# A change to a kernel

A Trainium2 kernel in raw Bass. Each change is traced through the code before it is run; then its result is given, and at the end why.

## The inputs

From the reference program:

~~~python
kernel_name = 'mk_dlrm_tower_d1_rec_r8_f53d0b'
~~~

The reference program's inputs, by name, type and shape:

~~~text
dense_ctx: float32 [2048, 16]
ids: int32 [2048, 40]
tbl_0: float32 [12500, 32]
tbl_1: float32 [1000, 32]
tbl_2: float32 [12500, 32]
tbl_3: float32 [12500, 32]
tbl_4: float32 [1250, 32]
tbl_5: float32 [1250, 32]
tbl_6: float32 [12500, 32]
tbl_7: float32 [1250, 32]
tbl_8: float32 [12500, 32]
tbl_9: float32 [1000, 32]
tbl_10: float32 [12500, 32]
tbl_11: float32 [125000, 32]
tbl_12: float32 [125000, 32]
tbl_13: float32 [125000, 32]
tbl_14: float32 [1000, 32]
tbl_15: float32 [1250, 32]
tbl_16: float32 [1250, 32]
tbl_17: float32 [1250, 32]
tbl_18: float32 [1250, 32]
tbl_19: float32 [1000, 32]
tbl_20: float32 [125000, 32]
tbl_21: float32 [125000, 32]
tbl_22: float32 [12500, 32]
tbl_23: float32 [125000, 32]
tbl_24: float32 [1000, 32]
tbl_25: float32 [12500, 32]
tbl_26: float32 [1000, 32]
tbl_27: float32 [1250, 32]
tbl_28: float32 [12500, 32]
tbl_29: float32 [1000, 32]
tbl_30: float32 [12500, 32]
tbl_31: float32 [1000, 32]
tbl_32: float32 [1000, 32]
tbl_33: float32 [12500, 32]
tbl_34: float32 [12500, 32]
tbl_35: float32 [1000, 32]
tbl_36: float32 [1250, 32]
tbl_37: float32 [12500, 32]
tbl_38: float32 [1250, 32]
tbl_39: float32 [1000, 32]
W_top1: float32 [796, 512]
b_top1: float32 [512]
W_top2: float32 [512, 256]
b_top2: float32 [256]
W_top3: float32 [256, 1]
L0_rec_W: float32 [780, 32, 32]
~~~

## The kernel

This version passes the check below.

~~~python
import numpy as np
import concourse.bass as bass
from concourse import mybir
from contextlib import ExitStack
FP32 = mybir.dt.float32
FP32R = mybir.dt.float32r
INT32 = mybir.dt.int32
ALU = mybir.AluOpType
ACT = mybir.ActivationFunctionType
P = 128
BATCH, FIELDS, DIM = 2048, 40, 32
DENSE, HID1, HID2 = 16, 512, 256
PAIRS = FIELDS * (FIELDS - 1) // 2
HALVES = 2
TB = HALVES * P
TILES = BATCH // TB
PER = P // DIM
STAGES = FIELDS // PER
LEFTS = FIELDS - 1
GROUPS = [(c, m) for c in range(STAGES) for m in range(c + 1)]
NG = len(GROUPS)
GROUPS_BEFORE = [c * (c + 1) // 2 for c in range(STAGES + 1)]
Z_SLOTS = P // (PER * PER)
Z_BLOCKS = -(-NG // Z_SLOTS)
SCRATCH = 4096
PROD_SLOTS = 3
TURNS = 3
def lefts(c, m):
    return [i for i in range(PER * m, PER * m + PER) if i < PER * c + PER - 1]
def first_stage(i):
    return (i + 1) // PER
def chunk_at(i, c):
    return sum(STAGES - first_stage(x) for x in range(i)) + c - first_stage(i)
CHUNKS = chunk_at(LEFTS - 1, STAGES - 1) + 1
def pair(i, j):
    return i * FIELDS - i * (i + 1) // 2 + j - i - 1
def new_lefts(c):
    return [i for i in range(PER * c - 1, PER * c + PER - 1) if i >= 0]
PE_BATCHES = 4
BATCH_ORDER = [0, 4, 5, 1, 6, 2, 7, 3, 8, 9]
def pieces(c):
    width = STAGES - c
    parts = -(-width // PER)
    cuts = [width * x // parts for x in range(parts + 1)]
    return [(i, a, b - a) for i in new_lefts(c) for a, b in zip(cuts, cuts[1:])]
PIECES = [(c, *piece) for c in range(PE_BATCHES) for piece in pieces(c)]
PIECES_TO = [sum(x[0] <= c for x in PIECES) for c in range(PE_BATCHES)]
def jobs_of(first, last):
    jobs = {k: [] for k in range(NG)}
    if first:
        for p, (c, *_) in enumerate(PIECES[PIECES_TO[0]:], PIECES_TO[0]):
            at = (p - PIECES_TO[c - 1]) * c // len(pieces(c))
            jobs[GROUPS_BEFORE[c - 1] + at].append(("piece", p, 0))
    for c in range(1, STAGES if last else STAGES + 1):
        for x in range(TURNS):
            m = min(c - 1, x + 1) if c < STAGES else STAGES - 1 - TURNS + x
            jobs[GROUPS_BEFORE[c - 1] + m].append(("turn", c, x))
    for t in range(Z_BLOCKS - 1):
        for m in range(HID1 // P):
            jobs[Z_SLOTS * (t + 1) + 3 + m].append(("hid1", t, m))
    if not first:
        for m in range(HID1 // P):
            jobs[2 + m].append(("hid1", Z_BLOCKS - 1, m))
        for k, job in ((14, ("hid2", 0, 0)), (15, ("hid2", 0, 1)), (19, ("hid2", 1, 0)),
                       (20, ("hid2", 1, 1)), (25, ("out", 0, 0))):
            jobs[k].append(job)
    return jobs
JOBS = {(first, last): jobs_of(first, last) for first, last in ((True, False), (False, False), (False, True))}
TAIL = HID2 // P + 1
def z_rows():
    rows = np.full((P, Z_BLOCKS), PAIRS + DENSE, np.int32)
    for k, (c, m) in enumerate(GROUPS):
        for i in lefts(c, m):
            for s in range(PER):
                if PER * c + s > i:
                    rows[P // PER * (i % PER) + PER * (k % Z_SLOTS) + s, k // Z_SLOTS] = pair(i, PER * c + s)
    for d in range(DENSE):
        rows[P // PER * (d // PER) + PER * (Z_SLOTS - 1) + d % PER, Z_BLOCKS - 1] = PAIRS + d
    return rows
def constants():
    ones = np.zeros((P, Z_SLOTS, P // PER), np.float32)
    for p in range(P):
        for r in range(Z_SLOTS):
            ones[p, r, PER * r + p // DIM] = 1.0
    copy2 = np.zeros((PER, DIM, PER + 2, DIM), np.float32)
    for e in range(DIM):
        copy2[:, e, 2:4, e] = 1.0
    return {"ident": np.eye(P, dtype=np.float32), "ones": ones, "z_rows": z_rows(),
            "copy2": copy2.reshape(P, (PER + 2) * DIM)}
def dlrm_tower_kernel(nc, ids, tables, dense, w_pairs, w_top1, b_top1, w_top2, b_top2, w_top3,
                      ident_in, ones_in, z_rows_in, copy2_in, out):
    ids_v = ids.rearrange("(t h p) f -> p t h f", p=P, h=HALVES)
    dense_v = dense.rearrange("(t h p) (a d) -> t h p a d", p=P, h=HALVES, a=PER)
    out_v = out.rearrange("(t b) o -> t o b", b=TB)
    w2_v = w_top2.rearrange("(t p) n -> p t n", p=P)
    w_v = w_pairs.rearrange("k e f -> e k f")
    ctx = ExitStack()
    with ctx:
        def sb(name, shape, dt=FP32):
            return ctx.enter_context(nc.sbuf_tensor(name, shape, dt))
        def pb(name, shape):
            return ctx.enter_context(nc.psum_tensor(name, shape, FP32))
        def sem(name):
            return ctx.enter_context(nc.semaphore(name))
        w_split = sb("w_split", [P, CHUNKS, P], FP32R)
        w1 = sb("w1", [P, Z_BLOCKS, HID1])
        w3 = sb("w3", [P, HID2 // P])
        b1 = sb("b1", [P, HID1 // P])
        b2 = sb("b2", [P, HID2 // P])
        ident = sb("ident_sb", [P, P])
        ones = sb("ones_sb", [P, Z_SLOTS, P // PER])
        rows_sb = sb("rows_sb", [P, Z_BLOCKS], INT32)
        ids_all = sb("ids_all", [P, TILES, HALVES, FIELDS], INT32)
        wide = (STAGES * P, (STAGES - PE_BATCHES) * P, (STAGES - PE_BATCHES - 1) * P)
        with nc.sbuf_tensor("w_raw0", [P, wide[0]], FP32) as raw0:
            pass
        w_lo0 = sb("w_lo0", [P, wide[0]], FP32R)
        w_raw = [raw0] + [sb(f"w_raw{x}", [P, wide[x]]) for x in (1, 2)]
        with nc.sbuf_tensor("w_hi0", [P, wide[0]], FP32R) as hi0:
            pass
        h2_y = sb("h2_y", [P, wide[0]])
        w_hi = [hi0] + [sb(f"w_hi{x}", [P, wide[x]], FP32R) for x in (1, 2)]
        copy2 = sb("copy2_sb", [P, (PER + 2) * DIM], FP32R)
        ids_now = sb("ids_now", [P, HALVES, FIELDS], INT32)
        rows = sb("rows", [P, STAGES, HALVES, PER * DIM])
        hilo = sb("hilo", [P, 2, HALVES * PER, 2, 2, DIM], FP32R)
        stack = sb("stack", [P, LEFTS, TB], FP32R)
        right = sb("right", [P, 2, TB])
        prod = sb("prod", [P, PROD_SLOTS, PER, TB])
        dense_pad = sb("dense_pad", [P, HALVES, PER, P // PER])
        z = sb("z", [P, 2, TB])
        h1 = w_raw[0][:, 0:HID1 // P * TB].rearrange("p (m b) -> p m b", b=TB)
        h2 = h2_y[:, 0:HID2 // P * TB].rearrange("p (m b) -> p m b", b=TB)
        y = h2_y[0:1, HID2 // P * TB:HID2 // P * TB + TB]
        w2 = [w_raw[1 + x][:, 0:2 * HID2].rearrange("p (t n) -> p t n", n=HID2) for x in range(2)]
        copy2_raw = prod[:, 0, 0, 0:(PER + 2) * DIM]
        t_ps = [pb(f"t_ps{s}", [P, PER, TB]) for s in range(2)]
        z_ps = pb("z_ps", [P, 2, TB])
        h1_ps = pb("h1_ps", [P, HID1 // P, TB])
        piece_ps = [h1_ps[:, 2 * x:2 * x + 2, :].rearrange("p m b -> p (m b)") for x in range(2)]
        aux_ps = pb("aux_ps", [P, 2, TB])
        ids_loaded = sem("ids_loaded")
        consts_loaded = sem("consts_loaded")
        mlp_loaded = sem("mlp_loaded")
        rows_loaded = sem("rows_loaded")
        w1_zeroed = sem("w1_zeroed")
        w1_loaded = sem("w1_loaded")
        raw_zeroed = sem("raw_zeroed")
        dense_zeroed = sem("dense_zeroed")
        dense_loaded = sem("dense_loaded")
        copy2_loaded = sem("copy2_loaded")
        copy2_ready = sem("copy2_ready")
        raw_loaded = [sem(f"raw_loaded{x}") for x in range(3)]
        lo_placed = [None] + [sem(f"lo_placed{x}") for x in (1, 2)]
        hi_placed = [None] + [sem(f"hi_placed{x}") for x in (1, 2)]
        piece_filled = sem("piece_filled")
        piece_taken = sem("piece_taken")
        w_hi_made = sem("w_hi_made")
        w_lo_made = sem("w_lo_made")
        ids_copied = sem("ids_copied")
        stages_begun = sem("stages_begun")
        gathered = [sem(f"gathered{c}") for c in range(STAGES)]
        hi_ready = sem("hi_ready")
        hilo_ready = sem("hilo_ready")
        turned = sem("turned")
        turn_taken = sem("turn_taken")
        t_ready = sem("t_ready")
        prod_ready = sem("prod_ready")
        prod_used = sem("prod_used")
        z_whole = sem("z_whole")
        z_taken = sem("z_taken")
        z_used = sem("z_used")
        h1_taken = sem("h1_taken")
        tail_filled = sem("tail_filled")
        tail_taken = sem("tail_taken")
        y_free = sem("y_free")
        y_stored = sem("y_stored")
        block = ctx.enter_context(nc.Block())
        CONSTS, MLP_LOADS = 2, 5
        STAGE_INC = 16 * PER * HALVES
        STAGE_TURNS = STAGES * TURNS
        def slot(c):
            return 0 if c < PE_BATCHES else 1 + (c - PE_BATCHES) % 2
        def before(c):
            return [x for x in range(c) if slot(x) == slot(c)]
        def batch(c):
            for i in new_lefts(c):
                q = i + 1 - PER * c
                yield i, q, slice(q * DIM, (q + 1) * DIM)
        def raw_loads(c):
            return sum(16 * len(new_lefts(x)) for x in before(c) + [c])
        def placed(c):
            return 2 * raw_loads(c)
        def made(c):
            return BATCH_ORDER.index(c) + 1
        @block.sync
        def _(sp):
            sp.dma_start(ids_all[:, :, :, :], ids_v).then_inc(ids_loaded, 16)
            def load_batch(c):
                for i, q, at in batch(c):
                    sp.dma_start(
                        w_raw[slot(c)][at, q * DIM:(STAGES - c) * P].rearrange("e (k f) -> e k f", f=DIM),
                        w_v[:, pair(i, i + 1):pair(i, i + 1) + FIELDS - 1 - i, :],
                    ).then_inc(raw_loaded[slot(c)], 16)
            def place_batch(c):
                sp.wait_ge(w_lo_made, made(c))
                for part, of, to in ((1, w_raw[slot(c)][:, :], lo_placed),
                                     (0, w_hi[slot(c)][:, :].bitcast(FP32), hi_placed)):
                    for i, _, at in batch(c):
                        for q in (2 * part, 2 * part + 1):
                            sp.dma_start(w_split[q * DIM:(q + 1) * DIM, chunk_at(i, c):
                                                 chunk_at(i, STAGES - 1) + 1, :].bitcast(FP32),
                                         of[at, 0:(STAGES - c) * P].rearrange("p (c x) -> p c x", x=P),
                                         ).then_inc(to[slot(c)], 16)
            def load_dense(n):
                for h in range(HALVES):
                    sp.dma_start(dense_pad[:, h, :, P // PER - PER:P // PER],
                                 dense_v[n, h]).then_inc(dense_loaded, 16)
            sp.wait_ge(raw_zeroed, 1)
            load_batch(0)
            load_batch(PE_BATCHES)
            load_batch(PE_BATCHES + 1)
            sp.wait_ge(dense_zeroed, 1)
            load_dense(0)
            for c in range(PE_BATCHES, STAGES):
                place_batch(c)
                if c - PE_BATCHES + 1 < PE_BATCHES:
                    sp.wait_ge(raw_zeroed, 2 + c - PE_BATCHES)
                    load_batch(c - PE_BATCHES + 1)
                if c + 2 < STAGES:
                    sp.wait_ge(lo_placed[slot(c)], placed(c))
                    load_batch(c + 2)
            for x, c in enumerate((STAGES - 2, STAGES - 1)):
                sp.wait_ge(lo_placed[slot(c)], placed(c))
                sp.dma_start(w2[slot(c) - 1], w2_v[:, 2 * (slot(c) - 1):2 * slot(c), :]).then_inc(mlp_loaded, 16)
            with sp.Fori(1, TILES) as n:
                sp.wait_ge(z_whole, n)
                load_dense(n)
                sp.wait_ge(tail_taken, n * TAIL)
                sp.dma_start(out_v[n - 1], y).then_inc(y_stored, 16)
                sp.wait_ge(y_stored, n * 16)
                sp.sem_inc(y_free, 1)
            sp.wait_ge(tail_taken, TILES * TAIL)
            sp.dma_start(out_v[TILES - 1], y).then_inc(y_stored, 16)
            sp.wait_ge(y_stored, 16 * TILES)
        @block.gpsimd
        def _(pool):
            pool.wait_ge(ids_loaded, 16)
            def copy_ids(n, half):
                fields = slice(half * FIELDS // 2, (half + 1) * FIELDS // 2)
                nc.gpsimd.tensor_copy(ids_now[:, :, fields], ids_all[:, n, :, fields]).then_inc(ids_copied, 1)
                pool.wait_ge(ids_copied, n * 2 + half + 1)
            def tile(n, first):
                for c in range(STAGES):
                    if c in (0, 2):
                        half = c // 2
                        if not first:
                            for x in range(half * STAGES // 2, (half + 1) * STAGES // 2):
                                pool.wait_ge(gathered[x], n * STAGE_INC)
                        copy_ids(n, half)
                    if not first:
                        pool.wait_ge(turned, n * STAGE_TURNS + TURNS * (c + 1) - STAGE_TURNS)
                    pool.sem_inc(stages_begun, 1)
                    for f in range(PER):
                        for h in range(HALVES):
                            field = PER * c + f
                            nc.gpsimd.indirect_dma_start(
                                rows[:, c, h, f * DIM:(f + 1) * DIM], None, tables[field],
                                bass.IndirectOffsetOnAxis(ap=ids_now[:, h, field:field + 1], axis=0),
                            ).then_inc(gathered[c], 16)
                    if first and c == 2:
                        pool.wait_ge(rows_loaded, 16)
                        pool.wait_ge(w1_zeroed, 1)
                        for t in range(Z_BLOCKS):
                            nc.gpsimd.indirect_dma_start(
                                w1[:, t, :], None, w_top1,
                                bass.IndirectOffsetOnAxis(ap=rows_sb[:, t:t + 1], axis=0),
                                bounds_check=PAIRS + DENSE - 1, oob_is_err=False,
                            ).then_inc(w1_loaded, 16)
            tile(0, True)
            with pool.Fori(1, TILES) as n:
                tile(n, False)
        @block.scalar
        def _(act):
            act.dma_start(ident[:, :], ident_in).then_inc(consts_loaded, 16)
            act.dma_start(ones[:, :, :], ones_in).then_inc(consts_loaded, 16)
            act.dma_start(copy2_raw, copy2_in).then_inc(copy2_loaded, 16)
            act.dma_start(rows_sb[:, :], z_rows_in).then_inc(rows_loaded, 16)
            def load_mlp():
                with nc.allow_non_contiguous_dma(reason="a few columns of 128 values"):
                    act.dma_start(w3[:, :], w_top3.rearrange("(t p) o -> p (t o)", p=P)).then_inc(mlp_loaded, 16)
                    act.dma_start(b1[:, :], b_top1.rearrange("(t p) -> p t", p=P)).then_inc(mlp_loaded, 16)
                    act.dma_start(b2[:, :], b_top2.rearrange("(t p) -> p t", p=P)).then_inc(mlp_loaded, 16)
            def weights_hi(c):
                act.wait_ge(raw_loaded[slot(c)], raw_loads(c))
                if slot(c) and before(c):
                    act.wait_ge(hi_placed[slot(c)], placed(before(c)[-1]))
                cols = slice(0, (STAGES - c) * P)
                nc.scalar.activation(w_hi[slot(c)][:, cols], w_raw[slot(c)][:, cols],
                                     ACT.Copy).then_inc(w_hi_made, 1)
            def take_piece(p):
                c, i, first, chunks = PIECES[p]
                at = chunk_at(i, c) + first
                act.wait_ge(piece_filled, p + 1)
                nc.scalar.activation(w_split[:, at:at + chunks, :].rearrange("p c x -> p (c x)"),
                                     piece_ps[p % 2][:, 0:chunks * P], ACT.Copy).then_inc(piece_taken, 1)
            def rows_hi(n, c, fresh):
                act.wait_ge(gathered[c % STAGES], n * STAGE_INC + STAGE_INC * (1 + c // STAGES))
                if not fresh:
                    act.wait_ge(turned, n * STAGE_TURNS + TURNS * (c - 1))
                src = rows[:, c % STAGES].rearrange("p h (f e) -> p (h f) e", e=DIM)
                nc.scalar.activation(hilo[:, c % 2, :, :, 0, :],
                                     src.unsqueeze(2).to_broadcast([P, HALVES * PER, 2, DIM]),
                                     ACT.Copy).then_inc(hi_ready, 1)
            def take_turn(n, c, x, fresh):
                act.wait_ge(turned, n * STAGE_TURNS + TURNS * c + x + 1)
                if x < TURNS - 1:
                    i = PER * (c % STAGES) + 2 * x
                    wide = min(2, LEFTS - i)
                    nc.scalar.activation(stack[:, i:i + wide, :], aux_ps[:, 0:wide, :],
                                         ACT.Copy).then_inc(turn_taken, 1)
                else:
                    if not fresh:
                        act.wait_ge(prod_ready, n * NG + (GROUPS_BEFORE[c - 1] if c else
                                                          GROUPS_BEFORE[STAGES - 1] - NG))
                    nc.scalar.activation(right[:, c % 2, :], aux_ps[:, 0, :],
                                         ACT.Copy).then_inc(turn_taken, 1)
            def take_z(n, first, t):
                if t < Z_BLOCKS - 1:
                    act.wait_ge(prod_used, n * NG + Z_SLOTS * (t + 1))
                else:
                    act.wait_ge(z_whole, n + 1)
                if t >= 2:
                    act.wait_ge(z_used, n * Z_BLOCKS + t - 1)
                elif not first:
                    act.wait_ge(z_used, n * Z_BLOCKS)
                nc.scalar.activation(z[:, t % 2, :], z_ps[:, 0, :], ACT.Copy).then_inc(z_taken, 1)
            def take_h1(n):
                act.wait_ge(z_used, n * Z_BLOCKS)
                for m in range(HID1 // P):
                    last = nc.scalar.activation(h1[:, m, :], h1_ps[:, m, :], ACT.Relu, bias=b1[:, m:m + 1])
                last.then_inc(h1_taken, 1)
            def take_tail(n, kind, m):
                act.wait_ge(tail_filled, n * TAIL + (m + 1 if kind == "hid2" else TAIL) - TAIL)
                if kind == "hid2":
                    nc.scalar.activation(h2[:, m, :], aux_ps[:, 0, :], ACT.Relu,
                                         bias=b2[:, m:m + 1]).then_inc(tail_taken, 1)
                else:
                    act.wait_ge(y_free, n)
                    nc.scalar.activation(y, aux_ps[0:1, 0, :], ACT.Copy).then_inc(tail_taken, 1)
            def tile(n, first, last):
                if not first:
                    take_z(n - 1, False, Z_BLOCKS - 1)
                for k, (c, m) in enumerate(GROUPS):
                    if first and m == 0 and c + 1 < PE_BATCHES:
                        weights_hi(c + 1)
                    if m == 0 and not (last and c == STAGES - 1):
                        rows_hi(n, c + 1, fresh=first and c == 0)
                    for kind, x, y_ in JOBS[first, last][k]:
                        if kind == "piece":
                            take_piece(x)
                        elif kind == "turn":
                            take_turn(n, x, y_, fresh=first and x == 1)
                        elif kind == "hid1" and x == Z_BLOCKS - 1 and y_ == HID1 // P - 1:
                            take_h1(n)
                        elif kind == "out" or (kind == "hid2" and y_ == 1):
                            take_tail(n, kind, x)
                    if k > 0 and k % Z_SLOTS == 0:
                        take_z(n, first, k // Z_SLOTS - 1)
                    if first and m == 0 and PE_BATCHES + 2 + c < STAGES:
                        weights_hi(PE_BATCHES + 2 + c)
            act.wait_ge(copy2_loaded, 16)
            nc.scalar.activation(copy2[:, :], copy2_raw, ACT.Copy).then_inc(copy2_ready, 1)
            weights_hi(0)
            weights_hi(PE_BATCHES)
            for p in range(PIECES_TO[0]):
                take_piece(p)
            weights_hi(PE_BATCHES + 1)
            rows_hi(0, 0, fresh=True)
            load_mlp()
            for x in range(TURNS):
                take_turn(0, 0, x, fresh=True)
            tile(0, True, False)
            act.wait_ge(mlp_loaded, 16 * MLP_LOADS)
            with act.Fori(1, TILES - 1) as n:
                tile(n, False, False)
            tile(TILES - 1, False, True)
            take_z(TILES - 1, False, Z_BLOCKS - 1)
            take_h1(TILES)
            for kind, m in [("hid2", m) for m in range(HID2 // P)] + [("out", 0)]:
                take_tail(TILES, kind, m)
        @block.vector
        def _(dve):
            nc.vector.memset(w_raw[0][0:DIM, P:STAGES * P], 0.0)
            for x in range(3):
                last = nc.vector.memset(w_raw[x][:, 0:P], 0.0)
            last.then_inc(raw_zeroed, 1)
            nc.vector.memset(dense_pad[:, :, :, :], 0.0).then_inc(dense_zeroed, 1)
            dve.sem_inc(y_free, 1)
            def zero_again(c):
                dve.wait_ge(piece_filled, PIECES_TO[c - 1])
                nc.vector.memset(w_raw[0][:, 0:P], 0.0).then_inc(raw_zeroed, 1)
            def weights_lo(c):
                dve.wait_ge(w_hi_made, made(c))
                cols = slice(0, (STAGES - c) * P)
                raw = w_raw[slot(c)][:, cols]
                nc.vector.tensor_tensor(w_lo0[:, cols] if c < PE_BATCHES else raw, raw,
                                        w_hi[slot(c)][:, cols].bitcast(FP32),
                                        ALU.subtract).then_inc(w_lo_made, 1)
            def rows_lo(n, c):
                dve.wait_ge(hi_ready, n * STAGES + c + 1)
                src = rows[:, c % STAGES].rearrange("p h (f e) -> p (h f) e", e=DIM)
                nc.vector.tensor_tensor(hilo[:, c % 2, :, :, 1, :],
                                        src.unsqueeze(2).to_broadcast([P, HALVES * PER, 2, DIM]),
                                        hilo[:, c % 2, :, :, 0, :].bitcast(FP32),
                                        ALU.subtract).then_inc(hilo_ready, 1)
            def tile(n, first, last):
                for k, (c, m) in enumerate(GROUPS):
                    if m == 0:
                        dve.wait_ge(turn_taken, n * STAGE_TURNS + TURNS * (c + 1))
                    g = len(lefts(c, m))
                    dve.wait_ge(t_ready, n * NG + k + 1)
                    if k >= PROD_SLOTS:
                        dve.wait_ge(prod_used, n * NG + k + 1 - PROD_SLOTS)
                    elif k == 0 and not first:
                        dve.wait_ge(prod_used, n * NG)
                    nc.vector.tensor_tensor(
                        prod[:, k % PROD_SLOTS, 0:g, :], t_ps[k % 2][:, 0:g, :],
                        right[:, c % 2, :].unsqueeze(1).to_broadcast([P, g, TB]),
                        ALU.mult).then_inc(prod_ready, 1)
                    if first and m == 0 and c + 1 < PE_BATCHES:
                        weights_lo(c + 1)
                    if m == 0 and not (last and c == STAGES - 1):
                        rows_lo(n, c + 1)
                    if first and m == 0 and PE_BATCHES + 2 + c < STAGES:
                        weights_lo(PE_BATCHES + 2 + c)
                    if first and m == c and c + 2 < PE_BATCHES:
                        zero_again(c + 2)
            weights_lo(0)
            weights_lo(PE_BATCHES)
            weights_lo(PE_BATCHES + 1)
            rows_lo(0, 0)
            zero_again(1)
            nc.vector.memset(w1[:, :, :], 0.0).then_inc(w1_zeroed, 1)
            tile(0, True, False)
            with dve.Fori(1, TILES - 1) as n:
                tile(n, False, False)
            tile(TILES - 1, False, True)
        @block.tensor
        def _(pe):
            def fill_piece(p):
                c, i, first, chunks = PIECES[p]
                q = i + 1 - PER * c
                at, cols = slice(q * DIM, (q + 1) * DIM), slice(first * P, (first + chunks) * P)
                if p == 0 or PIECES[p - 1][0] != c:
                    pe.wait_ge(w_lo_made, made(c))
                if p >= 2:
                    pe.wait_ge(piece_taken, p - 1)
                to = piece_ps[p % 2][:, 0:chunks * P]
                nc.tensor.matmul(to, copy2[at, 2 * DIM:(PER + 2) * DIM], w_hi[0][at, cols],
                                 start=True, stop=False, tile_position=(q * DIM, 0))
                nc.tensor.matmul(to, copy2[at, 0:P], w_lo0[at, cols],
                                 start=False, stop=True, tile_position=(q * DIM, 0),
                                 ).then_inc(piece_filled, 1)
            def transform(n, first, k):
                c, m = GROUPS[k]
                if m == 0:
                    pe.wait_ge(turn_taken, n * STAGE_TURNS + TURNS * c + TURNS - 1)
                    if first:
                        if c < PE_BATCHES:
                            pe.wait_ge(piece_taken, PIECES_TO[c])
                        else:
                            pe.wait_ge(lo_placed[slot(c)], placed(c))
                            pe.wait_ge(hi_placed[slot(c)], placed(c))
                if k >= 2:
                    pe.wait_ge(prod_ready, n * NG + k - 1)
                elif not first:
                    pe.wait_ge(prod_ready, n * NG)
                for i in lefts(c, m):
                    last = nc.tensor.matmul(t_ps[k % 2][:, i % PER, :], w_split[:, chunk_at(i, c), :],
                                            stack[:, i, :], start=True, stop=True)
                last.then_inc(t_ready, 1)
            def sum_products(n, first, k):
                c, m = GROUPS[k]
                t, z_slot = divmod(k, Z_SLOTS)
                pe.wait_ge(prod_ready, n * NG + k + 1)
                if z_slot == 0 and not (first and t == 0):
                    pe.wait_ge(z_taken, n * Z_BLOCKS + t)
                in_block = range(Z_SLOTS * t, min(Z_SLOTS * t + Z_SLOTS, NG))
                for i in lefts(c, m):
                    a = i % PER
                    at = [x for x in in_block if len(lefts(*GROUPS[x])) > a]
                    last = nc.tensor.matmul(
                        z_ps[a * DIM:(a + 1) * DIM, 0, :], ones[:, z_slot, :], prod[:, k % PROD_SLOTS, a, :],
                        start=(k == at[0]), stop=(k == at[-1] and t < Z_BLOCKS - 1),
                        tile_position=(0, a * DIM))
                last.then_inc(prod_used, 1)
            def add_dense(n):
                pe.wait_ge(dense_loaded, n * 16 * HALVES + 16 * HALVES)
                for h in range(HALVES):
                    for a in range(PER):
                        last = nc.tensor.matmul(
                            z_ps[a * DIM:(a + 1) * DIM, 0, h * P:(h + 1) * P],
                            dense_pad[:, h, a, :], ident[:, :], start=False, stop=(h == HALVES - 1),
                            tile_position=(0, a * DIM))
                last.then_inc(z_whole, 1)
            def turn(n, c, x):
                pe.wait_ge(hilo_ready, n * STAGES + c + 1)
                src_c, i = c % STAGES, PER * (c % STAGES) + 2 * x
                if x < TURNS - 1:
                    for d in range(min(2, LEFTS - i)):
                        for h in range(HALVES):
                            src = hilo[:, c % 2, h * PER + 2 * x + d].rearrange("p r q e -> p (r q e)")
                            last = nc.tensor.transpose(aux_ps[:, d, h * P:(h + 1) * P],
                                                       src.bitcast(FP32), ident[:, :])
                else:
                    for h in range(HALVES):
                        last = nc.tensor.transpose(aux_ps[:, 0, h * P:(h + 1) * P],
                                                   rows[:, src_c, h, :], ident[:, :])
                last.then_inc(turned, 1)
            def hid1(t, m):
                return nc.tensor.matmul(h1_ps[:, m, :], w1[:, t, m * P:(m + 1) * P], z[:, t % 2, :],
                                        start=(t == 0 and m % 2 == 0), stop=(t == Z_BLOCKS - 1),
                                        skip_group_check=True)
            def hid2(m, half):
                for t in (2 * half, 2 * half + 1):
                    last = nc.tensor.matmul(aux_ps[:, 0, :], w2[half][:, t % 2, m * P:(m + 1) * P], h1[:, t, :],
                                            start=(t == 0), stop=(t == HID1 // P - 1))
                return last
            def out_row():
                for t in range(HID2 // P):
                    last = nc.tensor.matmul(aux_ps[0:1, 0, :], w3[:, t:t + 1], h2[:, t, :],
                                            start=(t == 0), stop=(t == HID2 // P - 1))
                return last
            def first_layer(n, first, t, m):
                if m == 0:
                    if first and t == 0:
                        pe.wait_ge(w1_loaded, 16 * Z_BLOCKS)
                    pe.wait_ge(z_taken, n * Z_BLOCKS + t + 1)
                    if t == 0 and not first:
                        pe.wait_ge(h1_taken, n)
                last = hid1(t, m)
                if m == HID1 // P - 1:
                    last.then_inc(z_used, 1)
            def tail(n, kind, m, half):
                if kind == "hid2":
                    if m == 0 and half == 0:
                        pe.wait_ge(h1_taken, n)
                    elif half == 0:
                        pe.wait_ge(tail_taken, n * TAIL + m - TAIL)
                    last = hid2(m, half)
                    if half == 1:
                        last.then_inc(tail_filled, 1)
                else:
                    pe.wait_ge(tail_taken, n * TAIL - 1)
                    out_row().then_inc(tail_filled, 1)
            def tile(n, first, last_tile):
                tail_before = False
                taken = 0
                for k, (c, m) in enumerate(GROUPS):
                    transform(n, first, k)
                    if k >= 2:
                        sum_products(n, first, k - 2)
                    elif k == 0 and not first:
                        sum_products(n - 1, False, NG - 1)
                        add_dense(n - 1)
                    for kind, x, y_ in JOBS[first, last_tile][k]:
                        if kind == "piece":
                            fill_piece(x)
                        elif kind == "turn":
                            pe.wait_ge(turn_taken, n * STAGE_TURNS + TURNS * x + y_)
                            if tail_before:
                                pe.wait_ge(tail_taken, n * TAIL + taken - TAIL)
                                tail_before = False
                            turn(n, x, y_)
                        elif kind == "hid1":
                            if x == Z_BLOCKS - 1:
                                pe.wait_ge(z_taken, n * Z_BLOCKS)
                                last = hid1(x, y_)
                                if y_ == HID1 // P - 1:
                                    last.then_inc(z_used, 1)
                            else:
                                first_layer(n, first, x, y_)
                        else:
                            if not tail_before:
                                turns = sum(j[0] == "turn" for kk in range(k + 1)
                                            for j in JOBS[first, last_tile][kk])
                                pe.wait_ge(turn_taken, n * STAGE_TURNS + TURNS + turns)
                            tail(n, kind, x, y_)
                            tail_before = True
                            taken = x + 1 if kind == "hid2" else TAIL
                sum_products(n, first, NG - 2)
            pe.wait_ge(consts_loaded, 16 * CONSTS)
            pe.wait_ge(copy2_ready, 1)
            for p in range(PIECES_TO[0]):
                fill_piece(p)
            for x in range(TURNS):
                if x:
                    pe.wait_ge(turn_taken, x)
                turn(0, 0, x)
            tile(0, True, False)
            pe.wait_ge(mlp_loaded, 16 * MLP_LOADS)
            with pe.Fori(1, TILES - 1) as n:
                tile(n, False, False)
            tile(TILES - 1, False, True)
            sum_products(TILES - 1, False, NG - 1)
            add_dense(TILES - 1)
            pe.wait_ge(z_taken, TILES * Z_BLOCKS)
            for m in range(HID1 // P):
                last = hid1(Z_BLOCKS - 1, m)
            last.then_inc(z_used, 1)
            pe.wait_ge(turn_taken, TILES * STAGE_TURNS)
            for m in range(HID2 // P):
                for half in range(2):
                    tail(TILES, "hid2", m, half)
            tail(TILES, "out", 0, 0)
def kernel(**inputs):
    import concourse.bacc as bacc
    from concourse.bass_utils import run_bass_kernel_spmd
    nc = bacc.Bacc("TRN2", target_bir_lowering=False, num_devices=1, dynamic_dma_scratch_size=SCRATCH)
    names = ["ids"] + [f"tbl_{f}" for f in range(FIELDS)] + [
        "dense_ctx", "L0_rec_W", "W_top1", "b_top1", "W_top2", "b_top2", "W_top3"]
    arrays = {f"in_{name}": np.ascontiguousarray(inputs[name]) for name in names}
    arrays |= {f"const_{name}": a for name, a in constants().items()}
    args = [nc.dram_tensor(name, a.shape, mybir.dt.from_np(a.dtype), kind="ExternalInput").ap()
            for name, a in arrays.items()]
    out = nc.dram_tensor("out", (BATCH, 1), FP32, kind="ExternalOutput").ap()
    dlrm_tower_kernel(nc, args[0], args[1:1 + FIELDS], *args[1 + FIELDS:], out)
    r = run_bass_kernel_spmd(nc, [arrays], core_ids=[0])
    return r.results[0]["out"]
~~~

## The check

Each version is built for the chip and then run in the instruction-level simulator with its race detector on. The run must end, and the outputs must be finite and agree with the reference within bounds. A version can fail by a data race, a semaphore race, a deadlock, NaN or inf, wrong values, a read of memory that it has not written, or a refusal by the build. The simulator fills memory that was never written with NaN and refuses most reads of bytes that still belong to an earlier tile. The race detector takes semaphore waits and drains, with what follows from them, as order. Queue order serves between TensorE's matmuls and transposes, except in the row-tile case below; on another engine it does not order a compute instruction's write after an earlier compute instruction's read, whatever the distance. It also counts as data races, when nothing orders them, two engines on one PSUM bank and 32-partition quadrant, reads included; two matmuls from different row tiles of one tiling mode into one bank and quadrant; and two Pool instructions in which different Q7 cores both read or both write the same 16 partitions, the cores being counted from each operand's start partition. A wait on an engine's compute instruction covers its earlier compute instructions. Most reads of SBUF or PSUM bytes last written under another tensor's name are refused, padding included.

## Change 1, to the kernel above

~~~diff
--- before.py
+++ after.py
@@ -22,7 +22,7 @@
 GROUPS_BEFORE = [c * (c + 1) // 2 for c in range(STAGES + 1)]
 Z_SLOTS = P // (PER * PER)
 Z_BLOCKS = -(-NG // Z_SLOTS)
-SCRATCH = 4096
+SCRATCH = 3072
 PROD_SLOTS = 3
 TURNS = 3
 def lefts(c, m):
@@ -37,7 +37,14 @@
 def new_lefts(c):
     return [i for i in range(PER * c - 1, PER * c + PER - 1) if i >= 0]
 PE_BATCHES = 4
-BATCH_ORDER = [0, 4, 5, 1, 6, 2, 7, 3, 8, 9]
+BATCH_ORDER = [0, 4, 5, 1, 2, 6, 3, 7, 8, 9]
+PARTS_BEFORE = {0: 2, 1: 3}
+PARTS_AFTER = {0: 6, 1: 7, 3: 8, 6: 9}
+PREPARE = {2: (0, (1, 1, 2)), 3: (1, (3, 3, 4)), 4: (4, (6, 7, 8)), 5: (8, (11, 12, 13)),
+           6: (14, (17, 18, 19)), 7: (21, (24, 25, 26)), 8: (28, (32, 33, 34)), 9: (37, (41, 42, 43)),
+           STAGES: (45, (48, 49, 50)), STAGES + 1: (49, (52, 53, 54))}
+AHEAD = 2
+PARTS_AT = {at: c for c, (at, _) in PREPARE.items()}
 def pieces(c):
     width = STAGES - c
     parts = -(-width // PER)
@@ -48,13 +55,14 @@
 def jobs_of(first, last):
     jobs = {k: [] for k in range(NG)}
     if first:
-        for p, (c, *_) in enumerate(PIECES[PIECES_TO[0]:], PIECES_TO[0]):
-            at = (p - PIECES_TO[c - 1]) * c // len(pieces(c))
-            jobs[GROUPS_BEFORE[c - 1] + at].append(("piece", p, 0))
-    for c in range(1, STAGES if last else STAGES + 1):
-        for x in range(TURNS):
-            m = min(c - 1, x + 1) if c < STAGES else STAGES - 1 - TURNS + x
-            jobs[GROUPS_BEFORE[c - 1] + m].append(("turn", c, x))
+        for c, groups in ((2, (0,)), (3, (1, 2))):
+            for p in range(PIECES_TO[c - 1], PIECES_TO[c]):
+                at = groups[(p - PIECES_TO[c - 1]) * len(groups) // len(pieces(c))]
+                jobs[at].append(("piece", p, 0))
+    for c, (_, groups) in PREPARE.items():
+        if c < STAGES or not last:
+            for x, k in enumerate(groups):
+                jobs[k].append(("turn", c, x))
     for t in range(Z_BLOCKS - 1):
         for m in range(HID1 // P):
             jobs[Z_SLOTS * (t + 1) + 3 + m].append(("hid1", t, m))
@@ -107,7 +115,8 @@
         w3 = sb("w3", [P, HID2 // P])
         b1 = sb("b1", [P, HID1 // P])
         b2 = sb("b2", [P, HID2 // P])
-        ident = sb("ident_sb", [P, P])
+        ident_r = sb("ident_r", [P, P], FP32R)
+        ident = ident_r[:, :].bitcast(FP32)
         ones = sb("ones_sb", [P, Z_SLOTS, P // PER])
         rows_sb = sb("rows_sb", [P, Z_BLOCKS], INT32)
         ids_all = sb("ids_all", [P, TILES, HALVES, FIELDS], INT32)
@@ -125,7 +134,7 @@
         rows = sb("rows", [P, STAGES, HALVES, PER * DIM])
         hilo = sb("hilo", [P, 2, HALVES * PER, 2, 2, DIM], FP32R)
         stack = sb("stack", [P, LEFTS, TB], FP32R)
-        right = sb("right", [P, 2, TB])
+        right = sb("right", [P, 3, TB])
         prod = sb("prod", [P, PROD_SLOTS, PER, TB])
         dense_pad = sb("dense_pad", [P, HALVES, PER, P // PER])
         z = sb("z", [P, 2, TB])
@@ -134,6 +143,7 @@
         y = h2_y[0:1, HID2 // P * TB:HID2 // P * TB + TB]
         w2 = [w_raw[1 + x][:, 0:2 * HID2].rearrange("p (t n) -> p t n", n=HID2) for x in range(2)]
         copy2_raw = prod[:, 0, 0, 0:(PER + 2) * DIM]
+        ident_raw = prod[:, 0, 1, 0:P]
         t_ps = [pb(f"t_ps{s}", [P, PER, TB]) for s in range(2)]
         z_ps = pb("z_ps", [P, 2, TB])
         h1_ps = pb("h1_ps", [P, HID1 // P, TB])
@@ -176,9 +186,14 @@
         y_free = sem("y_free")
         y_stored = sem("y_stored")
         block = ctx.enter_context(nc.Block())
-        CONSTS, MLP_LOADS = 2, 5
+        MLP_LOADS = 5
         STAGE_INC = 16 * PER * HALVES
         STAGE_TURNS = STAGES * TURNS
+        def right_slot(c):
+            return 2 if c % STAGES == 1 else c % STAGES % 2
+        def right_before(c):
+            return {1: GROUPS_BEFORE[2] - NG, 0: GROUPS_BEFORE[9] - NG, 3: 0}.get(
+                c % STAGES, GROUPS_BEFORE[c % STAGES - 1]) + c // STAGES * NG
         def slot(c):
             return 0 if c < PE_BATCHES else 1 + (c - PE_BATCHES) % 2
         def before(c):
@@ -193,15 +208,15 @@
             return 2 * raw_loads(c)
         def made(c):
             return BATCH_ORDER.index(c) + 1
+        def load_batch(queue, c):
+            for i, q, at in batch(c):
+                queue.dma_start(
+                    w_raw[slot(c)][at, q * DIM:(STAGES - c) * P].rearrange("e (k f) -> e k f", f=DIM),
+                    w_v[:, pair(i, i + 1):pair(i, i + 1) + FIELDS - 1 - i, :],
+                ).then_inc(raw_loaded[slot(c)], 16)
         @block.sync
         def _(sp):
             sp.dma_start(ids_all[:, :, :, :], ids_v).then_inc(ids_loaded, 16)
-            def load_batch(c):
-                for i, q, at in batch(c):
-                    sp.dma_start(
-                        w_raw[slot(c)][at, q * DIM:(STAGES - c) * P].rearrange("e (k f) -> e k f", f=DIM),
-                        w_v[:, pair(i, i + 1):pair(i, i + 1) + FIELDS - 1 - i, :],
-                    ).then_inc(raw_loaded[slot(c)], 16)
             def place_batch(c):
                 sp.wait_ge(w_lo_made, made(c))
                 for part, of, to in ((1, w_raw[slot(c)][:, :], lo_placed),
@@ -217,19 +232,16 @@
                     sp.dma_start(dense_pad[:, h, :, P // PER - PER:P // PER],
                                  dense_v[n, h]).then_inc(dense_loaded, 16)
             sp.wait_ge(raw_zeroed, 1)
-            load_batch(0)
-            load_batch(PE_BATCHES)
-            load_batch(PE_BATCHES + 1)
+            load_batch(sp, 0)
+            load_batch(sp, PE_BATCHES)
+            load_batch(sp, PE_BATCHES + 1)
             sp.wait_ge(dense_zeroed, 1)
             load_dense(0)
             for c in range(PE_BATCHES, STAGES):
                 place_batch(c)
-                if c - PE_BATCHES + 1 < PE_BATCHES:
-                    sp.wait_ge(raw_zeroed, 2 + c - PE_BATCHES)
-                    load_batch(c - PE_BATCHES + 1)
                 if c + 2 < STAGES:
                     sp.wait_ge(lo_placed[slot(c)], placed(c))
-                    load_batch(c + 2)
+                    load_batch(sp, c + 2)
             for x, c in enumerate((STAGES - 2, STAGES - 1)):
                 sp.wait_ge(lo_placed[slot(c)], placed(c))
                 sp.dma_start(w2[slot(c) - 1], w2_v[:, 2 * (slot(c) - 1):2 * slot(c), :]).then_inc(mlp_loaded, 16)
@@ -282,7 +294,7 @@
                 tile(n, False)
         @block.scalar
         def _(act):
-            act.dma_start(ident[:, :], ident_in).then_inc(consts_loaded, 16)
+            act.dma_start(ident_raw, ident_in).then_inc(copy2_loaded, 16)
             act.dma_start(ones[:, :, :], ones_in).then_inc(consts_loaded, 16)
             act.dma_start(copy2_raw, copy2_in).then_inc(copy2_loaded, 16)
             act.dma_start(rows_sb[:, :], z_rows_in).then_inc(rows_loaded, 16)
@@ -304,6 +316,9 @@
                 act.wait_ge(piece_filled, p + 1)
                 nc.scalar.activation(w_split[:, at:at + chunks, :].rearrange("p c x -> p (c x)"),
                                      piece_ps[p % 2][:, 0:chunks * P], ACT.Copy).then_inc(piece_taken, 1)
+            def load_after_pieces(c):
+                act.wait_ge(raw_zeroed, c + 1)
+                load_batch(act, c)
             def rows_hi(n, c, fresh):
                 act.wait_ge(gathered[c % STAGES], n * STAGE_INC + STAGE_INC * (1 + c // STAGES))
                 if not fresh:
@@ -321,9 +336,8 @@
                                          ACT.Copy).then_inc(turn_taken, 1)
                 else:
                     if not fresh:
-                        act.wait_ge(prod_ready, n * NG + (GROUPS_BEFORE[c - 1] if c else
-                                                          GROUPS_BEFORE[STAGES - 1] - NG))
-                    nc.scalar.activation(right[:, c % 2, :], aux_ps[:, 0, :],
+                        act.wait_ge(prod_ready, n * NG + right_before(c))
+                    nc.scalar.activation(right[:, right_slot(c), :], aux_ps[:, 0, :],
                                          ACT.Copy).then_inc(turn_taken, 1)
             def take_z(n, first, t):
                 if t < Z_BLOCKS - 1:
@@ -352,34 +366,45 @@
                 if not first:
                     take_z(n - 1, False, Z_BLOCKS - 1)
                 for k, (c, m) in enumerate(GROUPS):
-                    if first and m == 0 and c + 1 < PE_BATCHES:
-                        weights_hi(c + 1)
-                    if m == 0 and not (last and c == STAGES - 1):
-                        rows_hi(n, c + 1, fresh=first and c == 0)
+                    if first and k in PARTS_BEFORE:
+                        weights_hi(PARTS_BEFORE[k])
+                    if k in PARTS_AT and not (last and PARTS_AT[k] >= STAGES):
+                        rows_hi(n, PARTS_AT[k], fresh=False)
                     for kind, x, y_ in JOBS[first, last][k]:
                         if kind == "piece":
                             take_piece(x)
+                            if x == PIECES_TO[2] - 1:
+                                load_after_pieces(3)
                         elif kind == "turn":
-                            take_turn(n, x, y_, fresh=first and x == 1)
+                            take_turn(n, x, y_, fresh=first and x == 3)
                         elif kind == "hid1" and x == Z_BLOCKS - 1 and y_ == HID1 // P - 1:
                             take_h1(n)
                         elif kind == "out" or (kind == "hid2" and y_ == 1):
                             take_tail(n, kind, x)
                     if k > 0 and k % Z_SLOTS == 0:
                         take_z(n, first, k // Z_SLOTS - 1)
-                    if first and m == 0 and PE_BATCHES + 2 + c < STAGES:
-                        weights_hi(PE_BATCHES + 2 + c)
-            act.wait_ge(copy2_loaded, 16)
+                    if first and k in PARTS_AFTER:
+                        weights_hi(PARTS_AFTER[k])
+            act.wait_ge(copy2_loaded, 32)
+            nc.scalar.activation(ident_r[:, :], ident_raw, ACT.Copy)
             nc.scalar.activation(copy2[:, :], copy2_raw, ACT.Copy).then_inc(copy2_ready, 1)
             weights_hi(0)
-            weights_hi(PE_BATCHES)
+            weights_hi(4)
             for p in range(PIECES_TO[0]):
                 take_piece(p)
-            weights_hi(PE_BATCHES + 1)
+            load_after_pieces(1)
+            weights_hi(5)
             rows_hi(0, 0, fresh=True)
             load_mlp()
             for x in range(TURNS):
                 take_turn(0, 0, x, fresh=True)
+            weights_hi(1)
+            rows_hi(0, 1, fresh=True)
+            for p in range(PIECES_TO[0], PIECES_TO[1]):
+                take_piece(p)
+            load_after_pieces(2)
+            for x in range(TURNS):
+                take_turn(0, 1, x, fresh=True)
             tile(0, True, False)
             act.wait_ge(mlp_loaded, 16 * MLP_LOADS)
             with act.Fori(1, TILES - 1) as n:
@@ -426,21 +451,24 @@
                         dve.wait_ge(prod_used, n * NG)
                     nc.vector.tensor_tensor(
                         prod[:, k % PROD_SLOTS, 0:g, :], t_ps[k % 2][:, 0:g, :],
-                        right[:, c % 2, :].unsqueeze(1).to_broadcast([P, g, TB]),
+                        right[:, right_slot(c), :].unsqueeze(1).to_broadcast([P, g, TB]),
                         ALU.mult).then_inc(prod_ready, 1)
-                    if first and m == 0 and c + 1 < PE_BATCHES:
-                        weights_lo(c + 1)
-                    if m == 0 and not (last and c == STAGES - 1):
-                        rows_lo(n, c + 1)
-                    if first and m == 0 and PE_BATCHES + 2 + c < STAGES:
-                        weights_lo(PE_BATCHES + 2 + c)
-                    if first and m == c and c + 2 < PE_BATCHES:
-                        zero_again(c + 2)
+                    if first and k in PARTS_BEFORE:
+                        weights_lo(PARTS_BEFORE[k])
+                    if k in PARTS_AT and not (last and PARTS_AT[k] >= STAGES):
+                        rows_lo(n, PARTS_AT[k])
+                    if first and k == 0:
+                        zero_again(3)
+                    if first and k in PARTS_AFTER:
+                        weights_lo(PARTS_AFTER[k])
             weights_lo(0)
-            weights_lo(PE_BATCHES)
-            weights_lo(PE_BATCHES + 1)
+            weights_lo(4)
+            zero_again(1)
+            weights_lo(5)
             rows_lo(0, 0)
-            zero_again(1)
+            weights_lo(1)
+            rows_lo(0, 1)
+            zero_again(2)
             nc.vector.memset(w1[:, :, :], 0.0).then_inc(w1_zeroed, 1)
             tile(0, True, False)
             with dve.Fori(1, TILES - 1) as n:
@@ -501,7 +529,7 @@
                     for a in range(PER):
                         last = nc.tensor.matmul(
                             z_ps[a * DIM:(a + 1) * DIM, 0, h * P:(h + 1) * P],
-                            dense_pad[:, h, a, :], ident[:, :], start=False, stop=(h == HALVES - 1),
+                            dense_pad[:, h, a, :], ident, start=False, stop=(h == HALVES - 1),
                             tile_position=(0, a * DIM))
                 last.then_inc(z_whole, 1)
             def turn(n, c, x):
@@ -511,12 +539,12 @@
                     for d in range(min(2, LEFTS - i)):
                         for h in range(HALVES):
                             src = hilo[:, c % 2, h * PER + 2 * x + d].rearrange("p r q e -> p (r q e)")
-                            last = nc.tensor.transpose(aux_ps[:, d, h * P:(h + 1) * P],
-                                                       src.bitcast(FP32), ident[:, :])
+                            last = nc.tensor.transpose(
+                                aux_ps[:, d, h * P:(h + 1) * P].bitcast(FP32R), src, ident_r[:, :])
                 else:
                     for h in range(HALVES):
                         last = nc.tensor.transpose(aux_ps[:, 0, h * P:(h + 1) * P],
-                                                   rows[:, src_c, h, :], ident[:, :])
+                                                   rows[:, src_c, h, :], ident)
                 last.then_inc(turned, 1)
             def hid1(t, m):
                 return nc.tensor.matmul(h1_ps[:, m, :], w1[:, t, m * P:(m + 1) * P], z[:, t % 2, :],
@@ -585,19 +613,20 @@
                             if not tail_before:
                                 turns = sum(j[0] == "turn" for kk in range(k + 1)
                                             for j in JOBS[first, last_tile][kk])
-                                pe.wait_ge(turn_taken, n * STAGE_TURNS + TURNS + turns)
+                                pe.wait_ge(turn_taken, n * STAGE_TURNS + TURNS * AHEAD + turns)
                             tail(n, kind, x, y_)
                             tail_before = True
                             taken = x + 1 if kind == "hid2" else TAIL
                 sum_products(n, first, NG - 2)
-            pe.wait_ge(consts_loaded, 16 * CONSTS)
+            pe.wait_ge(consts_loaded, 16)
             pe.wait_ge(copy2_ready, 1)
-            for p in range(PIECES_TO[0]):
-                fill_piece(p)
-            for x in range(TURNS):
-                if x:
-                    pe.wait_ge(turn_taken, x)
-                turn(0, 0, x)
+            for c in range(AHEAD):
+                for p in range(PIECES_TO[c - 1] if c else 0, PIECES_TO[c]):
+                    fill_piece(p)
+                for x in range(TURNS):
+                    if c or x:
+                        pe.wait_ge(turn_taken, TURNS * c + x)
+                    turn(0, c, x)
             tile(0, True, False)
             pe.wait_ge(mlp_loaded, 16 * MLP_LOADS)
             with pe.Fori(1, TILES - 1) as n:
~~~

### Trace

1. The diff, in order:
 - `SCRATCH` goes from 4096 to 3072 bytes of DMA scratch.
 - `BATCH_ORDER` swaps 2 with 6 and 3 with 7. `PARTS_BEFORE`, `PARTS_AFTER`, `PREPARE` and `PARTS_AT` replace the stage-based schedule.
 - `jobs_of` places pieces at k=0,1,2 and turns at the `PREPARE` groups, including stage 11 (stage 1 of the next tile).
 - `ident_r` is FP32R, with `ident` a bitcast of it; `right` grows from 2 to 3 slots; `ident_raw` is staged in `prod`.
 - `right_slot` and `right_before` are new. `load_batch` takes a queue, and batches 1 to 3 move from SP to ACT.
 - The ACT, DVE and PE orders follow the new tables. Split-row transposes become FP32R. The tail wait uses `TURNS * AHEAD`.

2. Space. `right` gains 256×4 = 1024 bytes per partition, the scratch gives back 1024, and `ident_r` has `ident_sb`'s size. The sum is unchanged. The Trainium skill does not state a granularity for the scratch. Each gather still has 128 rows and nothing else about the gathers changes.

3. Setup constants. `ident_raw` is `prod[:, 0, 1, 0:P]`; `copy2_raw` is `prod[:, 0, 0, 0:192]`; they are disjoint. Both loads increment `copy2_loaded`, and ACT waits for 32. The identity copy has no increment, but the next ACT instruction gives `copy2_ready`, which covers it, and PE waits on that. `consts_loaded` now receives only `ones`, and PE waits for 16. The first DVE product into `prod` waits `t_ready`, which follows from `copy2_ready`. These counts agree.

4. FP32R transposes. `src` is `hilo`, written as FP32R by ACT (high) and DVE (low); `ident_r` is written as FP32R by ACT. The output is `aux_ps[...].bitcast(FP32R)`, so input and output types match, as the Trainium skill's PSUM page says of transposes: they write the input dtype uncast. The element is 4 bytes, so the narrow-write pairing does not arise. The values are already rounded to FP32R, and the transpose writes them uncast, which keeps them. The right operand, unsplit `rows`, keeps the FP32 transpose with the bitcast identity.

5. Does the prologue deadlock? ACT: hi(0), hi(4), take pieces 0, `load_after_pieces(1)` waiting `raw_zeroed` 2, hi(5). DVE: lo(0), lo(4), `zero_again(1)`, lo(5). The zeroing needs pieces 0 filled; PE fills them after `w_lo_made` 1, and ACT takes them. Next, rows_hi/lo(0,0) and turns 0; hi(1), rows_hi(0,1); lo(1), rows_lo(0,1). PE pieces 1 wait `w_lo_made` 4, given by lo(1). Then `zero_again(2)` gives `raw_zeroed` 3 for load 2. No wait points backward.

6. Slot 0 bytes. `w_lo0` takes the address that `raw0` gave back, so a load for batch 1 destroys batch 0's low part. Could PE still be reading it? `zero_again(1)` waits `piece_filled` at `PIECES_TO[0]`, and the ACT load waits that zeroing. The same wait orders DVE's own write after its lo(0) read, through `w_lo_made`. Batch 1 has q=0..3; row group q is loaded from column q·32, and the zeroing covers columns 0:128, so hi(1) reads only bytes freshly written as `w_raw0`. Hi(1) overwrites `w_hi[0]` after ACT has taken all pieces 0. The same holds for batches 2 and 3. `raw_loaded[0]` has increments from two queues, but ACT waits out each batch before issuing the next.

7. Order of parts in tile 0. ACT at k=0: hi(2), rows_hi(2), pieces 2, load 3, hi(6); at k=1: hi(3), rows_hi(3), four pieces, turns, hi(7); then hi(8) at k=3 and hi(9) at k=6. Whole order: 0,4,5,1,2,6,3,7,8,9, equal to `BATCH_ORDER`. DVE matches. At k=0 `zero_again(3)` waits pieces 2, which PE fills after lo(2); then `raw_zeroed` 4 releases load 3. Hi(6) needs SP's `place_batch(4)` at `w_lo_made` 2 and then load 6; both are independent of pieces. Pieces 3 wait count 7, given by lo(3) after lo(6). Stages 2 and 3 begin at k=3 and 6, after pieces 2 and 3.

8. `right` reuse. Stage 2 writes slot 0 after `GROUPS_BEFORE[1]` = 1 product; stage 3 writes slot 1 after n·55, when the former stage 9 is done. Stage 9 waits 36, the end of stage 7. Stage 10 waits -10+55 = 45, the end of stage 8. Stage 11 waits 3-55+55 = 3, the end of stage 1 in slot 2. Each wait is the last reader of its slot.

9. `stack` and `hilo`. Stage 10 overwrites `stack` 0..3 at k=48; their last reader is the transform at k=45. Stage 11 overwrites 4..7 at k=52, last read at k=46. `turned` follows these reads in PE's order, since matmuls complete in program order per the TensorE page of the Trainium skill. `rows_hi` of c waits `turned` 3(c-1), meaning both readers of that `hilo` slot's previous stage are past; for c=11 that is 30, reached at k=43. `hilo_ready` stays n·10+c+1 because stages 0 and 1 are done beforehand: c=2 makes 3.

10. Do middle tiles stall? Turns for stage 5 are at 11..13, with `rows_lo` at k=8; stage 5 starts at k=15. At k=8 ACT issues rows_hi(5) before `take_z`, which needs `prod_used` 8 from PE at k=9. At k=48 ACT takes turn (10,0) before `take_z` 5, which needs sum 47; PE does that at k=49 before turn (10,1). Next-tile gathers for stages 0 and 1 wait only for this tile's `turned` of those stages, so rows_hi(10) and rows_hi(11) at k=45 and 49 can be met.

11. `aux_ps` is one bank shared by turns and tail. At k=14 the turns counted are 12, so the wait is n·30+6+12 = n·30+18, all of stage 5. At k=17 the turn waits tail 1, taken by ACT at k=15. At k=19 the count is 15, giving 21, stage 6 complete, with the turn ahead of `hid2` in both job lists. At k=25 it is 17, giving 23, which is turn (7,1); `out` follows on both engines. The turn at k=26 waits the full tail. No engine pair meets on this bank unordered.

12. Last tile: stages 10 and 11 are skipped in jobs, ACT and DVE alike. `turn_taken` ends at `TILES`·30, matching PE's final wait. `h1_ps` as pieces is free by k=2, and hid1 first enters at k=11 after a later ACT instruction's `z_taken`.

13. No fault was found. The riskiest new access is ACT's `load_batch` into `w_raw0` over `w_lo0`, closed by `act.wait_ge(raw_zeroed, c + 1)` behind `dve.wait_ge(piece_filled, PIECES_TO[c - 1])`. What remains open is builder acceptance of the FP32R transpose and of a 3072-byte scratch. The forecast is a pass.

Verdict before the run: it passes the check (chance of passing: 79 in 100).

### Result

The version passed the check.

## Why change 1 passed

A near version deadlocked:

~~~text
DeadlockException: Deadlock detected!
simulate(): machine quiescent with 7 timeline(s) still parked — deadlock:
  Core 0: DVE waits for ACT, ACT waits for DVE.
  The program has branches, so an instruction said to be still to come may never run.
  Core 0: DVE is stuck at I-1514 (TensorTensor, kernel.py:432): w_hi_made (Sem120) is 5 and must be >= 6. ACT I-946 (Activation, kernel.py:311) would add 1, but comes 5 instructions after I-940, where ACT is stuck; 4 more instructions would add to it.
[cut]
~~~

From that version to this one:

~~~diff
--- before.py
+++ after.py
@@ -458,8 +458,8 @@
                     if k in PARTS_AT and not (last and PARTS_AT[k] >= STAGES):
                         rows_lo(n, PARTS_AT[k])
+                    if first and k == 0:
+                        zero_again(3)
                     if first and k in PARTS_AFTER:
                         weights_lo(PARTS_AFTER[k])
-                    if first and k == 0:
-                        zero_again(3)
             weights_lo(0)
             weights_lo(4)
~~~

A place that is easy to break is group k=0 of the first tile, where ACT and DVE each wait on the other's work. ACT takes the pieces of batch 2, then runs `load_after_pieces(3)`, which waits for `raw_zeroed` 4, and only afterwards `weights_hi(6)`. On DVE, `zero_again(3)` gives that fourth increment, and `weights_lo(6)` waits `w_hi_made` for `made(6)` = 6. The line that keeps this right is `if first and k == 0: zero_again(3)`, standing before `weights_lo(PARTS_AFTER[k])`. `zero_again(3)` needs only `piece_filled` for batch 2, and PE can fill those pieces once `weights_lo(2)` is done.

The near version puts the two the other way round. DVE then sits in a TensorTensor with `w_hi_made` at 5 and 6 needed. The five are batches 0, 4, 5, 1 and 2, so the waiter is `weights_lo(6)`; the 4 further increments fit batches 3, 7, 8 and 9. The missing one, ACT I-946, lies behind I-940, which is likely the `raw_zeroed` wait of `load_after_pieces(3)`: the printed part does not name that instruction. The rule comes from code and message: each engine's stream stops at an unmet wait, so the zeroing that releases ACT must precede the DVE wait on ACT's later work.

On a chip. No chip run of this version is shown, and a pass in the simulator leaves that open.

The trace in hindsight. The forecast was right. Step 7 came nearest: it gives the order hi(2), load 3, hi(6) on ACT and sees that `zero_again(3)` releases load 3. It settles the DVE side with "DVE matches" and never sets `zero_again(3)` against `weights_lo(6)`, the order that decides. Step 13 names the overwrite of `w_lo0` as the riskiest access; its closing waits hold, but the narrow margin was a deadlock. Step 10 is false in one word: the next tile's gathers do not wait only for `turned`. Before stage 0, `pool.wait_ge(gathered[x], n * STAGE_INC)` also waits for the current tile's gathers of stages 0 to 4, which complete without the next tile, so the conclusion holds. Step 9 is loose: `stack` 2 and 3 are overwritten at k=49 and 6 and 7 at k=53, later than it says, so its order holds too. The recounts agree: `made(1)` 4, `made(3)` 7, `raw_zeroed` 4, the `right_before` values 36, 45 and 3, and the tail waits 18, 21 and 23. Step 2 rested on the guess that the scratch shrinks SBUF use by 1024 bytes per partition. The result settles the doubts of step 13: the build took the FP32R transpose and the 3072-byte scratch.

To carry over. When loads move to a compute engine's queue behind a wait, list both engines' instructions in issue order and check that the increment releasing that wait comes before any wait for the blocked engine's later work.
